# A change to a kernel

A Trainium2 kernel in Tile. Each change is traced through the code before it is run; then its result is given, and at the end why.

## The inputs

From the reference program:

~~~python
kernel_name = 'mk_seq_postln_d4_jaxref_r8_78e143'
~~~

The reference program's inputs, by name, type and shape:

~~~text
L0_attn_x: float32 [1, 1024, 256]
L0_attn_Wq: float32 [256, 2048]
L0_attn_Wk: float32 [256, 512]
L0_attn_Wv: float32 [256, 512]
L0_attn_Wo: float32 [2048, 256]
L0_attn_lam: float32 [16]
L0_ffn_Wr: float32 [256, 8]
L0_ffn_Wg: float32 [8, 256, 256]
L0_ffn_Wu: float32 [8, 256, 256]
L0_ffn_Wd: float32 [8, 256, 256]
L1_attn_Wq: float32 [256, 2048]
L1_attn_bq: float32 [2048]
L1_attn_Wk: float32 [256, 2048]
L1_attn_bk: float32 [2048]
L1_attn_Wv: float32 [256, 2048]
L1_attn_bv: float32 [2048]
L1_attn_Wo: float32 [2048, 256]
L1_attn_bo: float32 [256]
L1_ffn_w_gate_up: float32 [2048, 256]
L1_ffn_w_proj: float32 [256, 1024]
L2_attn_W_qkv: float32 [768, 256]
L2_attn_W_proj: float32 [256, 256]
L2_ffn_gate_W_packed: int32 [2048, 128]
L2_ffn_gate_scales: float32 [2048, 8]
L2_ffn_up_W_packed: int32 [2048, 128]
L2_ffn_up_scales: float32 [2048, 8]
L2_ffn_down_W_packed: int32 [256, 1024]
L2_ffn_down_scales: float32 [256, 64]
L3_attn_Wq: float32 [2048, 256]
L3_attn_Wk: float32 [512, 256]
L3_attn_Wv: float32 [512, 256]
L3_attn_Wo: float32 [256, 2048]
L3_attn_q_scale: float32 [128]
L3_attn_k_scale: float32 [128]
L3_ffn_router_w: float32 [64, 256]
L3_ffn_gate_up_proj: float32 [64, 128, 256]
L3_ffn_down_proj: float32 [64, 256, 64]
L3_ffn_shared_gate_w: float32 [64, 256]
L3_ffn_shared_up_w: float32 [64, 256]
L3_ffn_shared_down_w: float32 [256, 64]
L3_ffn_shared_expert_gate_w: float32 [1, 256]
~~~

## The kernel

This version passes the check below. Parts that the changes do not touch are left out, as marked.

~~~python
import math
from contextlib import ExitStack, contextmanager
import ml_dtypes
import numpy as np
import concourse.bass as bass
import concourse.tile as tile
from concourse import mybir
from concourse._compat import with_exitstack
from concourse.masks import make_causal_mask, make_identity
F32 = mybir.dt.float32
F32R = mybir.dt.float32r
BF16 = mybir.dt.bfloat16
# ... lines 13 to 17 left out
P = 128
T = 1024
NT = T // P
D = 256
NC = D // P
HALF = 512
PAD = 64
NEG = -1e30
LN_EPS = 1e-5
class Kit:
    def __init__(self, ctx, tc):
        self.tc, self.nc = tc, tc.nc
        self.count = 0
        sizes = {
            "const": 1, "state": 1, "w": 10, "st": 16,
        }
        self.pools = {
            n: ctx.enter_context(tc.tile_pool(name=n, bufs=b)) for n, b in sizes.items()
        }
        self.later = []
        self.pools["dram"] = ctx.enter_context(
            tc.tile_pool(name="dram", bufs=1, space=bass.MemoryType.DRAM)
        )
        self.constants()
    @contextmanager
    def scope(self, wide=2, **sizes):
# ... lines 44 to 58 left out
    def tile(self, pool, shape, dtype=F32, tag=None, bufs=None):
        self.count += 1
        tag = tag or pool
        return self.pools[pool].tile(
            list(shape), dtype, tag=tag, name=f"{tag}_{self.count}", bufs=bufs
        )
    def wide(self):
        return self.tile("wide", [P, 2 * HALF])
    def bank(self):
        return self.tile("bank", [P, HALF])
# ... lines 69 to 76 left out
    def constants(self):
        nc = self.nc
        def const(tag, shape, dtype=F32):
            return self.tile("const", shape, dtype, tag)
        self.ident = const("ident", [P, P])
# ... lines 82 to 87 stand in the diff
        nc.gpsimd.memset(self.blocks, 0.0)
        for h in (0, 64):
            nc.gpsimd.memset(self.blocks[h : h + 64, h : h + 64], 1.0)
        iota = const("iota_i", [P, 8], I32)
        nc.gpsimd.iota(iota, pattern=[[1, 8]], base=0, channel_multiplier=0)
        self.iota8 = const("iota", [P, 8])
        nc.gpsimd.tensor_copy(self.iota8, iota)
        self.minus_half = const("minus_half", [P, 1])
        nc.gpsimd.memset(self.minus_half, -0.5)
        self.eps = {}
        for e in (LN_EPS, float(np.finfo(np.float32).eps), 1e-6, 128e-6):
            self.eps[e] = const(f"eps{len(self.eps)}", [P, 1])
# ... lines 100 to 117 left out
    def project_rows(self, out, weight, lo, n=P):
# ... lines 119 to 123 left out
        ps = self.bank()
# ... lines 125 to 131 left out
        ps = ps.rearrange("p (c n) -> p c n", c=NC)
# ... lines 133 to 140 left out
        for half in range(2):
            self.norm_half(half)
    def norm_half(self, half):
        tiles = range(4 * half, 4 * half + 4)
# ... lines 145 to 158 left out
    def power(self, v, n, eps, scale=1.0, tag=None):
        r = self.tile("st", [P, n], tag=tag, bufs=tag and 4)
        self.nc.vector.tensor_scalar(r, v, scale, eps, ALU.mult, ALU.add)
        self.nc.gpsimd.tensor_tensor(r, r, self.minus_half.to_broadcast([P, n]), ALU.pow)
        return r
    def rsqrt(self, v, n, eps, scale=1.0, tag=None):
        r = self.tile("st", [P, n], tag=tag, bufs=tag and 4)
        self.nc.scalar.activation(r, v, AF.Sqrt, bias=self.eps[eps], scale=scale)
        self.nc.vector.reciprocal(r, r)
        return r
    def gather(self, out, source, index):
        self.nc.gpsimd.indirect_dma_start(
            out=out, out_offset=None, in_=source,
            in_offset=bass.IndirectOffsetOnAxis(ap=index, axis=0),
# ... lines 173 to 183 stand in the diff
        if scale is not None:
            nc.gpsimd.tensor_tensor(low, top, scale, ALU.mult)
            top = low
        probs = self.tile("p4", [P, 2 * HALF])
        nc.scalar.activation(
            probs[:, :n], scores[:, :n], AF.Exp, bias=top,
            scale=1.0 if scale is None else scale, accum_out=total,
        )
        return probs, total
# ... lines 193 to 237 stand in the diff
        held = {}
        def add_up(i, half):
# ... lines 240 to 246 stand in the diff
                    acc[m][:, half * HALF : (half + 1) * HALF],
                    lhsT=down[:, m * P : (m + 1) * P], rhs=h, start=i == 0, stop=i == count - 1,
                )
        for i in range(count + self.LAG):
# ... lines 251 to 258 stand in the diff
                add_up(i - self.LAG, 1)
        self.add_ffn(acc, 1)
    def add_ffn(self, acc, half, scale=None):
        nc = self.nc
        yT = [self.tile("p4", [P, HALF]) for _ in range(NC)]
        cols = slice(half * HALF, (half + 1) * HALF)
        for m in range(NC):
            (nc.scalar.copy if m else nc.vector.tensor_copy)(yT[m], acc[m][:, cols])
        for t in range(4 * half, 4 * half + 4):
            ps = self.bank()[:, :D]
            for m in range(NC):
                nc.tensor.transpose(
                    ps[:, m * P : (m + 1) * P], yT[m][:, t % 4 * P : (t % 4 + 1) * P], self.ident
                )
            if scale is None:
# ... lines 274 to 280 left out
    def transpose_comb(self, parts, combT, t):
        n = combT.shape[0]
        ps = self.bank()[:n, : 2 * P]
        for i in range(2):
            self.nc.tensor.transpose(
                ps[:, i * P : (i + 1) * P], parts[:, i].rearrange("p s e -> p (s e)"), self.ident
            )
        self.nc.vector.tensor_copy(combT[:, t * P : (t + 2) * P], ps)
    def split3(self, parts, x, shape):
        nc = self.nc
        short = self.tile("st", shape, BF16, tag="short", bufs=2)
        for i in range(2):
            nc.vector.tensor_copy(short, x)
            nc.vector.tensor_copy(parts[i], short)
            nc.vector.tensor_tensor(parts[2], x, short, ALU.subtract)
            x = parts[2]
    def selector(self, n):
        t = self.tile("st", [3 * n, n], BF16, tag=f"select{n}", bufs=1)
        for i in range(3):
            cols = self.ident[: 3 * n, i * n : (i + 1) * n]
            if i == 0:
                self.nc.gpsimd.tensor_copy(t, cols)
# ... lines 303 to 327 stand in the diff
        self.k.catch_up()
# ... lines 329 to 342 stand in the diff
            if measure is not None:
                return measure
            self.rest.pop(0)
    def reach(self, pairs):
        while self.pairs < pairs:
            self.left -= self.step()
# ... lines 349 to 354 stand in the diff
                self.left -= measure
# ... lines 356 to 361 stand in the diff
    nc = k.nc
    k.near, k.near_first = (k.tile("mask", [P, 2, P], BF16, tag=n) for n in ("near", "near_first"))
    mask = k.tile("mask", [P, P])
    for h in range(2):
        rows = slice(h * 64, h * 64 + 64)
        nc.gpsimd.memset(mask, 0.0)
        for first in range(2):
            sides = ((h * 64 - 1, 1, -1), (PAD - h * 64, -1, 1))
            for base, step, mult in ((-PAD, 1, 0),) if first else sides:
                nc.gpsimd.affine_select(
                    out=mask, in_=mask, compare_op=ALU.is_ge, fill=NEG, base=base,
                    pattern=[[step, P]], channel_multiplier=mult,
                )
            for b in range(2):
                if first == 0:
# ... lines 377 to 379 left out
    k.same = k.tile("mask", [P, P], BF16, tag="same")
# ... lines 381 to 386 left out
def attn0(k, a):
# ... lines 388 to 410 left out
    for pair in range(2):
# ... lines 412 to 419 left out
    def rotated(weight, half, first, second, scale):
        parts = []
# ... lines 422 to 438 left out
    keys, queries = {}, {}
    def operands(g, half):
        if half == 0:
            keys[g] = [k.tile("k", [P, PAD + T]) for _ in range(2)]
# ... lines 443 to 450 left out
        for pair in range(2):
# ... lines 452 to 456 left out
    def make_values(t):
        vt = k.tile("v", [P, 512])
        ps = k.bank()
# ... lines 460 to 470 left out
    with k.in_order():
        for _ in operands(*runs[0]):
            pass
        units = [(g, t) for g in range(4) for t in range(NT)]
# ... lines 475 to 505 left out
def attn0_probs(k, t, g, queries, keys, lam):
    nc = k.nc
    sc = k.wide()
# ... lines 509 to 516 left out
    sc = sc.rearrange("p (r f b n) -> p r f b n", r=2, f=2, b=2)
# ... lines 518 to 542 left out
    by = total.rearrange("p (r f b) -> p r f b", r=2, f=2)
# ... lines 544 to 566 left out
def attn0_values(k, t, g, four, values, wo):
    nc = k.nc
    ps = k.bank()
    for i in range(4):
        nc.tensor.transpose(ps[:, i * P : (i + 1) * P], four[:, i, :], k.ident)
    pt = k.tile("pt", [P, 2, 2, P])
# ... lines 573 to 581 left out
    oT = k.tile("ot", [P, 4, 2, 64])
# ... lines 583 to 600 left out
def ffn0(k, a):
    nc = k.nc
    blocks = 2 * T // P + 7
# ... lines 604 to 611 left out
    for half in range(2):
# ... lines 613 to 624 left out
    before, all_ones = (k.tile("route", [P, P], BF16, tag=n, bufs=1) for n in ("before", "ones"))
# ... lines 626 to 638 left out
    ps = k.bank()[:, : NT * 8].rearrange("p (t e) -> p t e", t=NT)
# ... lines 640 to 674 left out
    for i, by in enumerate((1, 2, 4)):
# ... lines 676 to 679 left out
    at = k.tile("route", [P, NT, 8], tag="at", bufs=1)
# ... lines 681 to 687 left out
    slot = small([P, 2 * NT])
    nc.vector.tensor_reduce(slot, mine.rearrange("p k t e -> p (k t) e"), axis=AX.X, op=ALU.add)
    slots = k.tile("const", [P, 2 * NT], I32, tag="slots")
# ... lines 691 to 712 left out
    ps = k.bank()[:, : 2 * blocks].rearrange("p (i b) -> p i b", i=2)
# ... lines 714 to 731 left out
    prob = k.tile("const", [P, 2, NT], tag="prob")
# ... lines 733 to 743 left out
        ps = k.bank()[:, :D]
# ... lines 745 to 747 left out
    def turned(b):
# ... lines 749 to 752 left out
        ps, x = k.bank(), xTs.pop(b)
# ... lines 754 to 768 left out
        ps = k.bank()[:, :D]
# ... lines 770 to 777 left out
    with k.in_order():
        turned(0)
        for b in range(blocks + 2):
# ... lines 781 to 784 left out
            if 0 <= b - 1 < blocks:
                turned_hidden(b - 1)
            if 0 <= b - 2 < blocks:
                down(b - 2)
            tile_, late = divmod(b - 1, 2)
            if 0 <= tile_ < len(ternary_tiles):
                next(ternary_tiles[tile_], None)
                if not late and tile_ + 2 < len(ternary_tiles):
                    next(ternary_tiles[tile_ + 2])
    k.moe = results, slots, prob
def spread(k, select, combT, half):
    by = k.bank()[: select.shape[1]]
    k.nc.tensor.matmul(
        by, lhsT=select, rhs=combT[:, half * HALF : (half + 1) * HALF], start=True, stop=True
    )
# ... lines 800 to 806 stand in the diff
        nc.sync.dma_start(out=t, in_=a[f"L1_attn_{n}"])
    scaled_bq = k.tile("const", [P, 16], tag="scaled_bq")
    nc.vector.tensor_scalar(scaled_bq, bq, scale, None, ALU.mult)
    wq, ws, queries, keys, values = [], {}, {}, {}, {}
    def load(g):
        cols = slice(g * 512, (g + 1) * 512)
        ws[g] = []
        for n in ("L1_attn_Wk", "L1_attn_Wv"):
            ws[g].append(
# ... lines 816 to 818 left out
        ws[g].append(
# ... lines 820 to 829 left out
    for _ in load(0):
        pass
    bo = k.tile("bv", [P, D], tag="bo", bufs=1)
# ... lines 833 to 836 left out
        ps = k.bank()[:, :256]
        k.project(ps, lambda c: wq[j // 4][:, c, (j % 4) * P : (j % 4 + 1) * P], g * 256, 256)
        out = queries[g].rearrange("p h (t j) -> p h t j", j=16)[:, :, :, j]
        ps = ps.rearrange("p (h t) -> p h t", h=4)
        nc.scalar.activation(out, ps, AF.Identity, bias=scaled_bq[:, j : j + 1], scale=scale)
    def make_keys(g, h, half):
        if half == 0:
            keys[g, h] = k.tile("k", [P, T])
        ps, at = k.bank(), 4 * g + h
        k.project(ps, lambda c: ws[g][0][:, c, h * P : (h + 1) * P], half * HALF, HALF)
        nc.scalar.activation(
            keys[g, h][:, half * HALF : (half + 1) * HALF], ps, AF.Identity,
            bias=bk[:, at : at + 1],
        )
    def make_values(g, t):
        vt = values[g, t] = k.tile("v", [P, 512])
        ps = k.bank()
        k.project_rows(ps, lambda c: ws[g][1][:, c, :], t * P)
        nc.scalar.copy(vt, ps)
    pieces = []
    for g in range(4):
        pieces += [(make_queries, g, j) for j in range(16)]
        pieces += [(make_keys, g, 0, 0)]
        pieces += [(make_values, g, t) for t in range(4)]
        pieces += [(make_keys, g, *at) for at in ((0, 1), (1, 0), (1, 1))]
        pieces += [(make_values, g, t) for t in range(4, 8)]
        pieces += [(make_keys, g, h, half) for h in (2, 3) for half in range(2)]
    done = set()
    def project_next():
        piece = pieces.pop(0)
        piece[0](*piece[1:])
        done.add(piece)
        return 512 * COLUMN if piece[0] is make_queries else 1024 * COLUMN
    def before_values(g, t):
        return 16 * g if t >= 4 else 16 * (g - 1)
    def ensure(*piece):
        while piece not in done:
            kind, g = pieces[0][:2]
            if kind is make_values:
                pipe.reach(before_values(*pieces[0][1:]))
            pipe.left -= project_next()
    def more():
        if not pieces or pieces[0][1] > now[0] + 1:
            return None
        kind, g, i = pieces[0][:3]
        if kind is not make_queries and len(ws.get(g, ())) < 3:
            return None
        if kind is make_keys and 4 * g + i > 4 * now[0] + now[1] + 4:
            return None
        if kind is make_values and pipe.pairs < before_values(g, i):
            return None
        return project_next()
    units = [(g, h, half, s) for g in range(4) for h in range(4) for half in range(2) for s in range(4)]
    outs = {}
    def add_up(g, half):
        for s in range(4):
            y = k.bank()[:, :D]
            for h in range(4):
                nc.tensor.matmul(
                    y, lhsT=outs[g, h, half][:, s * P : (s + 1) * P], rhs=ws[g][2][:, h, :],
                    start=h == 0, stop=h == 3,
                )
            k.add_rows(4 * half + s, y)
# ... lines 900 to 912 stand in the diff
            outs[g, h, half] = k.tile("ot", [P, HALF])
        at = 4 * g + h
        nc.scalar.activation(
            outs[g, h, half][:, pair * 2 * P : (pair + 1) * 2 * P], out, AF.Identity,
            bias=bv[:, at : at + 1],
# ... lines 918 to 924 stand in the diff
    closing = {}
    def add_results(t):
        closing[t] = k.tile("st", [P, 4, 2], tag="stats", bufs=2)
        for j in (t, t + 1):
            for i in range(2):
                nc.vector.scalar_tensor_tensor(
                    k.x[:, j, :], gathered.pop(0), prob[:, i, j : j + 1], k.x[:, j, :],
                    ALU.mult, ALU.add,
# ... lines 933 to 935 left out
        at = t % 4
# ... lines 937 to 942 left out
    pipe = Pipe(k, 1.85, 0.36, more)
    with k.in_order(transfers=True):
        for t in range(NT):
            two = k.tile("ot", [P, 2, D])
# ... lines 947 to 957 left out
        for count, (g, h, half, s) in enumerate(units):
            now[:] = g, h
            if count == 96:
                pipe.base = 1.2
            if (h, half) == (1, 0) and g < 3:
                if s == 0:
                    loading = load(g + 1)
                next(loading, None)
            if s == 0:
                ensure(make_queries, g, 15)
                ensure(make_keys, g, h, half)
# ... lines 969 to 981 stand in the diff
        for _ in pipe.drain():
            pass
        for _ in beside:
            k.catch_up()
        k.catch_up()
def ternary(k, source, shape, out):
    nc = k.nc
    raw = k.tile("prep", shape, tag="raw", bufs=2)
# ... lines 990 to 992 left out
    size, sign, mean, over = (
        k.tile("prep", [P, HALF], BF16, tag=n, bufs=2) for n in ("size", "sign", "mean", "over")
# ... lines 995 to 998 left out
    ps = k.bank()
    nc.tensor.matmul(ps, lhsT=k.blocks, rhs=size, start=True, stop=True)
# ... lines 1001 to 1009 left out
def ffn1_weights(k, a):
    k.ternary = []
    for j in range(2):
        for n in ("gate", "up", "down"):
            k.ternary.append(k.tile("dram", [P, 2, HALF], BF16, tag=f"ternary_{n}{j}"))
# ... lines 1015 to 1025 left out
def ffn1(k, a):
    nc = k.nc
    tiles = [k.reload(t, F32R) for t in k.ternary]
    xs = [k.tile("parts", [P, NC, T], F32R) for _ in range(2)]
    for t in range(0, NT, 2):
        k.transpose_two(t, parts=xs)
    squares = k.tile("p4", [P, T])
# ... lines 1033 to 1040 left out
    def add_up(i, half):
        gate, up, down = tiles[i // 4 * 3 : i // 4 * 3 + 3]
        cols = slice(i % 4 * P, (i % 4 + 1) * P)
        down = down.rearrange("p a (b h) -> p (a b) h", b=2)[:, i % 4, :]
        g, u = k.bank(), k.bank()
        project(g, gate[:, :, cols], half * HALF)
        project(u, up[:, :, cols], half * HALF)
        s, h, square = (k.tile("t2", [P, HALF]) for _ in range(3))
        nc.scalar.activation(s, g, AF.Silu)
        nc.vector.tensor_tensor(h, s, u, ALU.mult)
        parts = [k.tile("t2", [P, HALF], F32R) for _ in range(2)]
        k.split2(h, *parts)
        total = squares[:, half * HALF : (half + 1) * HALF]
        if i == 0:
            nc.gpsimd.tensor_tensor(total, h, h, ALU.mult)
        else:
            nc.scalar.activation(square, h, AF.Square)
            nc.gpsimd.tensor_tensor(total, total, square, ALU.add)
        for m in range(NC):
            for n, part in enumerate(parts):
                nc.tensor.matmul(
                    acc[m][:, half * HALF : (half + 1) * HALF],
                    lhsT=down[:, m * P : (m + 1) * P], rhs=part,
                    start=i == n == 0, stop=i == 7 and n == 1,
                )
    def finish(half):
        ps = k.bank()[:, :4]
# ... lines 1068 to 1082 left out
def attn2(k, a):
# ... lines 1084 to 1089 left out
    odd, sides = (k.tile("const", [P, 1], tag=n) for n in ("odd", "sides"))
# ... lines 1091 to 1093 left out
    for pair in range(2):
# ... lines 1095 to 1099 left out
        ones.append(k.tile("tops", [P, P], F32R, tag=f"ones{pair}", bufs=1))
# ... lines 1101 to 1111 left out
    pick = k.tile("const", [P, P], tag="pick")
# ... lines 1113 to 1119 left out
    queries, keys = ([k.tile(n, [P, 2, T], F32R) for _ in range(4)] for n in "qk")
    ident, causal = (k.tile("tops", [P, P], BF16, tag=n, bufs=1) for n in ("ident_b", "causal_b"))
# ... lines 1122 to 1124 left out
    projected, parts, placed, whole = {}, {}, {}, set()
    def project(*what):
        n, c, half = what
# ... lines 1128 to 1131 left out
    def split_high(*what):
        parts[what] = [k.tile("parts", [P, HALF], F32R) for _ in range(2)]
# ... lines 1134 to 1146 left out
        ps = placed[n, ch, half] = k.wide().rearrange("p (i n) -> p i n", i=2)
        for pair in range(2):
# ... lines 1149 to 1167 left out
    def second_half():
        loads = []
        for c in range(2):
            for n, order in enumerate(((0, 1, 0, 1), (0, 0, 1, 1))):
# ... lines 1172 to 1175 left out
                to = k.tile("dram", [P, 4, HALF], tag=f"rows_{n}{c}")
# ... lines 1177 to 1182 left out
        for _ in range(3):
# ... lines 1184 to 1193 left out
    values = [k.tile("v", [P, 4, 16, 32]) for _ in range(2)]
# ... lines 1195 to 1209 left out
    def maxima(ch, half, top):
        assert (ch, half) in ready
        for s in range(4):
            b = 4 * half + s
            for pair in range(2):
                to = top[:, s, 2 * pair :: 64]
                st = k.tile("st", [P, 2, 2]) if half else None
                for i, lo in enumerate((0, HALF)[: half + 1]):
                    n = min(HALF, (b + 1) * P - lo)
                    last = lo + n == (b + 1) * P
                    sc = k.wide().rearrange("p (h n) -> p h n", h=2)
# ... lines 1221 to 1227 left out
                    for h in range(2 if last else 0):
                        nc.tensor.matmul(
                            sc[:, h, n - P : n], lhsT=ident, rhs=causal, start=False, stop=True,
                            skip_group_check=True,
# ... lines 1232 to 1239 left out
        both = top.rearrange("p s (h i) -> p s h i", h=2)
        for pair in range(2):
            nc.vector.tensor_copy(both[:, :, :, 2 * pair + 1], both[:, :, :, 2 * pair])
        ps = k.wide()[:, :HALF]
        for s in range(4):
            nc.tensor.transpose(ps[:, s * P : (s + 1) * P], top[:, s, :], k.ident)
        high = k.tile("parts", [P, HALF], F32R, tag="high", bufs=1)
        tall = k.tile("parts", [P, HALF], F32R, tag="tall", bufs=2)
        nc.scalar.activation(high, ps, AF.Copy, scale=sides)
        nc.vector.scalar_tensor_tensor(tall, ps, odd, high.bitcast(F32), ALU.mult, ALU.add)
        found[ch, half] = tall
    def attend(ch, half, out):
        def apply(b, pt):
            lo = max(0, b - 4 * half) * P
            for j in range(4):
                nc.tensor.matmul(
                    out[rows(j), lo:], lhsT=values[b // 4][:, b % 4, 4 * ch + j, :],
                    rhs=pt[:, j, lo:], start=b == 0, stop=b == 4 * half + 3,
                )
        before = None
        for b in range(4 * half + 4):
            diag = b - 4 * half
            lo = max(0, diag) * P
            pt = k.tile("pt", [P, 4, HALF])
            for pair in range(2):
                sc = k.wide().rearrange("p (h n) -> p h n", h=2)
                for h in range(2):
                    nc.tensor.matmul(
                        sc[:, h, lo:], lhsT=keys[ch][rows(h, 64), pair, b * P : (b + 1) * P],
                        rhs=queries[ch][rows(h, 64), pair, half * HALF + lo : (half + 1) * HALF],
                        start=True, stop=False, skip_group_check=True,
                    )
                for h in range(2):
                    nc.tensor.matmul(
                        sc[:, h, lo:], lhsT=ones[pair][rows(h, 64), :],
                        rhs=found[ch, half][rows(h, 64), lo:], start=False, stop=True,
                        skip_group_check=True,
                    )
                two = pt[:, 2 * pair : 2 * pair + 2, :]
                nc.scalar.activation(two[:, :, lo:], sc[:, :, lo:], AF.Exp)
                if diag >= 0:
                    part = two[:, :, lo : lo + P]
                    nc.gpsimd.affine_select(
                        out=part, in_=part, compare_op=ALU.is_ge, fill=0.0, base=0,
                        pattern=[[0, 2], [1, P]], channel_multiplier=-1,
                    )
                yield
            if before:
                apply(*before)
            before = b, pt
        yield
        apply(*before)
    def finish(ch, half, out, outs):
        sums = k.tile("ot", [P, HALF])
        nc.scalar.copy(sums, out)
        inv = k.tile("st", [P, 16], tag="inv", bufs=2)
# ... lines 1296 to 1300 left out
        for _ in range(4):
# ... lines 1302 to 1308 left out
        for _ in range(4):
            yield
        ps = k.wide()[:, :HALF]
        nc.tensor.matmul(ps, lhsT=pick, rhs=sums, start=True, stop=True)
# ... lines 1313 to 1323 left out
        for _ in range(2):
# ... lines 1325 to 1340 left out
    def finish_last(out, outs):
        sums, inv = k.tile("ot", [P, HALF]), k.tile("ot", [P, HALF])
        outs.append(sums)
        nc.scalar.copy(sums, out)
        ps = k.bank()
        nc.tensor.matmul(ps, lhsT=pick, rhs=sums, start=True, stop=True)
# ... lines 1347 to 1355 left out
    with k.in_order():
        units = [(ch, half) for half in range(2) for ch in range(4)]
# ... lines 1358 to 1375 left out
        for _ in range(2):
# ... lines 1377 to 1395 left out
        for _ in range(3):
# ... lines 1397 to 1399 left out
        for ch, half in units:
# ... lines 1401 to 1418 left out
def ffn2_weights(k, a):
    nc = k.nc
    k.dequantized = []
    work = [(j, n) for j in range(4) for n in ("gate", "up", "down")]
    def load_codes(j, n):
        packed = k.tile("prep", [P, HALF], I32, tag="packed", bufs=1)
# ... lines 1425 to 1434 left out
    def load_scales(j, n):
        scales = k.tile("prep", [P, HALF], tag="scales", bufs=1)
        if n != "down":
            rows = a[f"L2_ffn_{n}_scales"][:, j * 512 : (j + 1) * 512]
            nc.gpsimd.dma_start(out=scales, in_=rows.unsqueeze(1).to_broadcast([8, 16, 512]))
        for i in range(2 if n == "down" else 0):
            rows = a["L2_ffn_down_scales"][(2 * j + i) * 8 : (2 * j + i + 1) * 8, :]
            nc.gpsimd.dma_start(
                out=scales[:, i * D : (i + 1) * D],
                in_=rows.unsqueeze(1).to_broadcast([8, 16, D]),
            )
        return scales
    packed = load_codes(*work[0])
    yield
    scales = load_scales(*work[0])
# ... lines 1450 to 1456 stand in the diff
            nc.vector.tensor_scalar(
                size, packed, 22 - 4 * i, 7 << 22, ALU.logical_shift_left, ALU.bitwise_and
# ... lines 1459 to 1465 left out
            if i == 1 and after:
                packed = load_codes(*after)
# ... lines 1468 to 1479 stand in the diff
            yield
def ffn2(k, a):
# ... lines 1482 to 1484 left out
    def chunks():
        for j in range(4):
            gate, up, down = (k.reload(t) for t in k.dequantized[3 * j : 3 * j + 3])
            down = down.rearrange("p i (n h) -> p i n h", n=2)
            for n in range(2):
                for i in range(2):
                    units = slice(n * 256 + i, (n + 1) * 256, 2)
                    yield (
                        P, lambda c, w=gate, s=units: w[:, c, s],
                        lambda c, w=up, s=units: w[:, c, s], down[:, i, n, :], None,
                    )
    def hidden(g, u, half, more):
        t, h = (k.tile("t2", [P, HALF]) for _ in range(2))
        nc.scalar.activation(t, g, AF.Square)
        nc.vector.tensor_scalar(t, t, 0.044715, 1.0, ALU.mult, ALU.add)
        nc.vector.tensor_tensor(t, g, t, ALU.mult)
        nc.scalar.activation(t, t, AF.Tanh, scale=0.7978845608028654)
        nc.vector.scalar_tensor_tensor(h, t, 1.0, g, ALU.add, ALU.mult)
        nc.vector.scalar_tensor_tensor(h, h, 0.5, u, ALU.mult, ALU.mult)
        return h
# ... lines 1505 to 1511 stand in the diff
    wk, wv = (
        k.weights([P, NC, 512], a[n].rearrange("(c p) f -> p c f", p=P))
# ... lines 1514 to 1516 left out
    def load(g):
        cols = slice(g * 512, (g + 1) * 512)
# ... lines 1519 to 1522 left out
        ws[g].append(
# ... lines 1524 to 1526 left out
    for _ in load(0):
        pass
# ... lines 1529 to 1533 left out
    k.combT = [k.tile("w", [99, T], BF16) for _ in range(2)]
    k.closing, stats = [], {}
    def close(t):
        at = t % 4
        rstd = k.power(stats[t // 4][:, at : at + 2, 1], 2, LN_EPS, tag="root")
# ... lines 1539 to 1544 stand in the diff
        ps = k.bank()[:, :130].rearrange("p (t e) -> p t e", t=2)
        for i in range(2):
            k.project_rows(ps[:, i, :], lambda c: wr[:, c, :], (t + i) * P)
        logits, st = ps[:, :, :64], k.tile("st", [P, 4, 2], tag="route", bufs=2)
        low, total, inv, gate = (st[:, i, :] for i in range(4))
        probs, rest = (k.tile("t2", [P, 2, 64]) for _ in range(2))
        shape = [P, 2, 64]
        nc.vector.tensor_reduce(low, logits, axis=AX.X, op=ALU.max, negate=True)
        nc.vector.tensor_tensor(probs, logits, low.unsqueeze(2).to_broadcast(shape), ALU.add)
        nc.scalar.activation(probs, probs, AF.Exp)
        nc.scalar.activation(gate, ps[:, :, 64], AF.Exp, scale=-1.0)
        yield
        nc.vector.tensor_reduce(total, probs, axis=AX.X, op=ALU.add)
        nc.vector.reciprocal(inv, total)
        nc.vector.tensor_tensor(probs, probs, inv.unsqueeze(2).to_broadcast(shape), ALU.mult)
        for i in range(2):
            top = k.tile("st", [P, 8])
            nc.vector.max(top, probs[:, i, :])
            nc.vector.match_replace(rest[:, i, :], top, probs[:, i, :], 0.0)
        yield
        nc.vector.tensor_tensor(probs, probs, rest, ALU.subtract)
        nc.vector.tensor_reduce(total, probs, axis=AX.X, op=ALU.add)
        nc.vector.reciprocal(inv, total)
        comb = k.tile("t2", [P, 2, 2, 33])
        nc.vector.tensor_tensor(
            comb[:, :, :, :32], probs.rearrange("p t (g e) -> p t g e", g=2),
            inv.unsqueeze(2).unsqueeze(3).to_broadcast([P, 2, 2, 32]), ALU.mult,
        )
# ... lines 1573 to 1583 stand in the diff
    ones = k.tile("const", [P, 32], tag="ones32")
    nc.gpsimd.memset(ones, 1.0)
    raw, total, keys, values, queries, factors = {}, {}, {}, {}, {}, {}
    def make_rows(t):
        half = t // 4
        if t % 4 == 0:
            raw[half], total[half] = k.tile("raw", [P, 4, 512]), k.tile("st", [P, 16])
        ps = k.bank()
# ... lines 1592 to 1598 stand in the diff
                accum_out=total[half][:, t % 4 * 4 + h : t % 4 * 4 + h + 1],
            )
# ... lines 1601 to 1606 left out
    def make_keys(half, h):
        if half == 0:
            keys[h] = k.tile("k", [P, T])
        ps = k.bank()
        for t in range(4):
            nc.tensor.transpose(
                ps[:, t * P : (t + 1) * P], raw[half][:, t, h * P : (h + 1) * P], k.ident
# ... lines 1614 to 1617 left out
    def make_values(t):
        vt = values[t] = k.tile("v", [P, 512])
        ps = k.bank()
        k.project_rows(ps, lambda c: wv[:, c, :], t * P)
        nc.scalar.copy(vt, ps)
    squares = {}
    def make_queries(g, half, h):
        qt = queries[g, half, h] = k.tile("q", [P, HALF])
        ps = k.bank()
        k.project(ps, lambda c: ws[g][0][:, c, h * P : (h + 1) * P], half * HALF, HALF)
        nc.scalar.activation(qt, ps, AF.Copy, scale=qs)
        squares[h] = k.tile("t2", [P, HALF])
# ... lines 1630 to 1632 left out
        ps = k.bank()
# ... lines 1634 to 1637 left out
        added[g, half] = k.tile("t2", [P, HALF], tag="sums", bufs=1)
        nc.scalar.copy(added[g, half], ps)
    def make_factors(g, half):
        sums, ps = added.pop((g, half)), k.bank()
# ... lines 1642 to 1645 left out
        factors[g, half] = k.power(ps[:, ::32], 16, 128e-6, tag="factor")
    pieces = [(make_rows, t) for t in range(4)]
# ... lines 1648 to 1660 left out
        for half in range(2):
# ... lines 1662 to 1665 left out
    def project_next():
        piece = pieces.pop(0)
        piece[0](*piece[1:])
        done.add(piece)
        return measures.get(piece[0], 1024 * COLUMN)
    def ensure(*piece):
        while piece not in done:
            pipe.left -= project_next()
    def more():
        if not pieces or pieces[0][1:] in summed:
            return None
        if pieces[0][0] is make_sums:
            summed.append(pieces[0][1:])
        if pieces[0][0] in (make_queries, make_sums, make_factors):
            late = 2 * pieces[0][1] + pieces[0][2] > 2 * now[0] + now[1] // 4 + 2
            if late or pieces[0][1] not in ws:
# ... lines 1682 to 1692 stand in the diff
            outs[g, b] = k.tile("ot", [P, HALF])
        oT = outs[g, b]
# ... lines 1695 to 1701 stand in the diff
        if g == 3:
            if b % 4 == 0:
                stats[b // 4] = k.tile("st", [P, 4, 2], tag="stats", bufs=2)
            k.add_stats(b, stats[b // 4])
            if b % 2:
# ... lines 1707 to 1713 stand in the diff
                now[:] = g, b
                if g < 3:
                    if b == 0:
                        loading = load(g + 1)
                    if b in (1, 3):
                        next(loading)
                ensure(make_factors, g, b // 4)
# ... lines 1721 to 1734 stand in the diff
        for _ in pipe.drain():
            close_on()
def ffn3(k, a):
# ... lines 1738 to 1760 left out
    def hidden(g, u, half, p):
        n = g.shape[0]
        group, at = (1, 32) if n == 64 else (p // 16, p % 16 * 2)
        if half == 0:
            chosen[p] = k.tile("t2", [99, n], BF16, tag="t1", bufs=4)
# ... lines 1766 to 1769 left out
        by = spread(k, chosen[p], k.combT[group], half)
        s, h = (k.tile("t2", [P, HALF])[:n] for _ in range(2))
# ... lines 1772 to 1775 left out
    k.ffn(chunks(), 33, hidden, (step for steps in k.closing for step in steps))
STAGES = (attn0, ffn0, attn1, ffn1, attn2, ffn2, attn3, ffn3)
# ... lines 1778 to 1784 stand in the diff
    attn3: dict(q=12, k=4, v=8, pt=2, p4=2, turned=2, ot=3, t2=4, raw=2),
    ffn3: dict(p4=4, t2=8),
}
@with_exitstack
def four_layers(ctx: ExitStack, tc: tile.TileContext, a, out):
# ... lines 1790 to 1792 left out
    for stage in STAGES:
        with k.scope(**SCOPES[stage]):
            mine = {attn1: (), ffn1: (), ffn2: (), attn2: (0, 2), ffn3: ()}
# ... lines 1796 to 1800 left out
    for half in range(2):
# ... lines 1802 to 1805 left out
def rope_tables():
    inv = (1.0 / 10000.0 ** (np.arange(0, 128, 2, dtype=np.float32) / np.float32(128))).astype(
# ... lines 1808 to 1862 left out
~~~

## The check

Each version is built for the chip and then run in the instruction-level simulator with its race detector on. The run must end, and the outputs must be finite and agree with the reference within bounds. A version can fail by a data race, a semaphore race, a deadlock, NaN or inf, wrong values, a read of memory that it has not written, or a refusal by the build. The simulator fills memory that was never written with NaN and refuses most reads of bytes that still belong to an earlier tile. Tile gives a tile its slot at its first write; tiles of one tag take their slots in the order in which the code first writes them, while other ready work may be reordered; a deadlock over slots is found when the kernel is built.

## Change 1, to the kernel above

~~~diff
--- before.py
+++ after.py
@@ -82,6 +82,11 @@
         make_identity(nc, self.ident)
         self.causal = const("causal", [P, P])
         make_causal_mask(nc, self.causal, mask_val=NEG)
+        self.short_ident, self.short_causal = (
+            const(n, [P, P], BF16) for n in ("short_ident", "short_causal")
+        )
+        nc.gpsimd.tensor_copy(self.short_ident, self.ident)
+        nc.gpsimd.tensor_copy(self.short_causal, self.causal)
         self.ones = const("ones", [P, 1])
         nc.gpsimd.memset(self.ones, 1.0)
         self.blocks = const("blocks", [P, P], BF16)
@@ -173,11 +178,12 @@
         )
     def add_rows(self, t, y):
         self.nc.vector.tensor_tensor(self.x[:, t, :], y, self.x[:, t, :], ALU.add)
-    def exp_scores(self, scores, n, scale=None):
+    def exp_scores(self, scores, n, scale=None, masked=False):
         nc = self.nc
-        nc.vector.tensor_tensor(
-            scores[:, n - P : n], scores[:, n - P : n], self.causal, ALU.add
-        )
+        if not masked:
+            nc.vector.tensor_tensor(
+                scores[:, n - P : n], scores[:, n - P : n], self.causal, ALU.add
+            )
         st = self.tile("st", [P, 3])
         top, total, low = (st[:, i : i + 1] for i in range(3))
         nc.vector.tensor_reduce(top, scores[:, :n], axis=AX.X, op=ALU.max, negate=True)
@@ -193,45 +199,21 @@
     def norm_probs(self, probs, n, total):
         self.nc.vector.reciprocal(total, total)
         self.nc.gpsimd.tensor_scalar(probs[:, :n], probs[:, :n], total, 1.0, ALU.mult, ALU.mult)
-    def turn_probs(self, probs, blocks, pt, slot, both):
-        nc = self.nc
-        n = blocks * P
-        if not both or slot == 0:
-            self.turned = self.tile("turned", [P, (1 + both) * 2 * HALF])
-        squares = self.turned[:, : (1 + both) * n].rearrange(
-            "p (b s k q) -> p s b k q", b=4, s=1 + both, q=32
-        )
-        nc.vector.transpose(
-            squares[:, slot if both else 0],
-            probs[:, :n].rearrange("p (k i b) -> p b k i", b=4, i=32),
-        )
-        if both and slot == 0:
-            return
-        slots = slice(0, 2) if both else slice(slot, slot + 1)
-        for a in range(4):
-            nc.sync.dma_start(
-                out=pt.rearrange("p (s a) r -> p a s r", a=4)[:, a, slots, : n // 4],
-                in_=self.turned[a * 32 : a * 32 + 32, : (1 + both) * n].rearrange(
-                    "i (b s r) -> i b s r", b=4, s=1 + both
-                ),
-            )
-    def probs_tile(self, blocks):
-        n = min(n for n in self.pt_bufs if n >= blocks)
-        return self.tile("pt", [P, 8, n * 32], tag=f"pt{n}", bufs=self.pt_bufs[n])
-    def values(self, out, value, pt, b, last, first=0):
-        self.nc.tensor.matmul(
-            out[:, first * P :].rearrange("p (s q) -> p s q", q=32), lhsT=value,
-            rhs=pt[:, first * 4 :, b * 32 : b * 32 + 32], start=b == 0, stop=last,
-        )
-    def scores(self, query, key, n):
+    def scores(self, query, key, n, masked=False):
         s = self.wide()
         for lo in range(0, n, HALF):
             m = min(HALF, n - lo)
             self.nc.tensor.matmul(
-                s[:, lo : lo + m], lhsT=query, rhs=key(lo, m), start=True, stop=True
+                s[:, lo : lo + m], lhsT=query, rhs=key(lo, m), start=True,
+                stop=not masked or lo + m < n, skip_group_check=masked,
+            )
+        if masked:
+            self.nc.tensor.matmul(
+                s[:, n - P : n], lhsT=self.short_ident, rhs=self.short_causal, start=False,
+                stop=True, skip_group_check=True,
             )
         return s
-    LAG = 2
+    LAG = 3
     def ffn(self, chunks, count, hidden, before=iter(())):
         nc = self.nc
         acc = [self.wide() for _ in range(NC)]
@@ -240,7 +222,9 @@
             size, gate, up, down, more = held[i] if half == 0 else held.pop(i)
             g, u = self.bank()[:size], self.bank()[:size]
             self.project(g, gate, half * HALF, HALF)
+            next(before, None)
             self.project(u, up, half * HALF, HALF)
+            next(before, None)
             h = hidden(g, u, half, more)
             for m in range(NC):
                 nc.tensor.matmul(
@@ -251,8 +235,9 @@
             if i < count:
                 held[i] = next(chunks)
                 add_up(i, 0)
-            for _ in before:
-                pass
+            if i == self.LAG - 1:
+                for _ in before:
+                    pass
             if i == count - 1:
                 self.add_ffn(acc, 0)
             if i >= self.LAG:
@@ -303,25 +288,79 @@
             else:
                 self.nc.gpsimd.tensor_tensor(t, t, cols, ALU.add)
         return t
+class Pair:
+    def __init__(self, k, blocks, on_pe=False):
+        self.k, self.blocks, self.on_pe = k, blocks, on_pe
+        self.width = 32 * sum(blocks)
+        n = min(n for n in k.pt_bufs if n >= sum(blocks))
+        self.pt = k.tile("pt", [P, 4, n * 32], tag=f"pt{n}", bufs=k.pt_bufs[n])
+    def columns(self, slot):
+        lo = 32 * self.blocks[0] if slot else 0
+        return slice(lo, lo + 32 * self.blocks[slot])
+    def turn(self, probs, slot):
+        k, n = self.k, self.blocks[slot] * P
+        if slot == 0:
+            self.turned = k.tile("turned", [P, k.turned])[:, : 4 * self.width]
+        squares = self.turned.rearrange("p (b r) -> p b r", b=4)[:, :, self.columns(slot)]
+        k.nc.vector.transpose(
+            squares.rearrange("p b (k q) -> p b k q", q=32),
+            probs[:, :n].rearrange("p (k i b) -> p b k i", b=4, i=32),
+        )
+        if slot == 1:
+            for a in range(4):
+                k.nc.sync.dma_start(
+                    out=self.pt[:, a, : self.width],
+                    in_=self.turned[a * 32 : a * 32 + 32, :].rearrange("i (b r) -> i b r", b=4),
+                )
+    def turn_on_pe(self, probs, slot):
+        k, blocks = self.k, self.blocks[slot]
+        to = self.pt[:, :, self.columns(slot)].rearrange("p a (k q) -> p k a q", q=32)
+        for lo in range(0, blocks, 4):
+            m = min(4, blocks - lo)
+            ps = k.bank()[:, : m * P]
+            for i in range(m):
+                k.nc.tensor.transpose(
+                    ps[:, i * P : (i + 1) * P], probs[:, (lo + i) * P : (lo + i + 1) * P], k.ident
+                )
+            k.nc.scalar.copy(
+                to[:, lo : lo + m], ps.rearrange("p (k a q) -> p k a q", a=4, q=32)
+            )
+            yield m * 0.13
+    def values(self, out, value, b, last):
+        first = b >= self.blocks[0]
+        lo = 32 * self.blocks[0] if first else 0
+        rhs = self.pt[:, :, lo + b * 32 : lo + b * 32 + 32]
+        if not first:
+            rhs = self.pt[:, :, : 64 * self.blocks[0]].rearrange("p a (s r) -> p s a r", s=2)
+            rhs = rhs[:, :, :, b * 32 : b * 32 + 32]
+        out = out[:, P:] if first else out
+        self.k.nc.tensor.matmul(
+            out.rearrange("p (a q) -> p a q", q=32) if first
+            else out.rearrange("p (s a q) -> p s a q", s=2, q=32),
+            lhsT=value, rhs=rhs, start=b == 0, stop=last,
+        )
 COLUMN = 1 / 600
 class Pipe:
     LAG = 5
-    def __init__(self, k, base, slope, more, both=False):
-        self.k, self.base, self.slope, self.more, self.both = k, base, slope, more, both
+    def __init__(self, k, base, slope, more):
+        self.k, self.base, self.slope, self.more = k, base, slope, more
         self.pairs = 0
         self.soon = []
+        self.turning = []
         self.first, self.rest, self.queued, self.left = None, [], [], 0.0
     def then(self, steps):
         self.queued.append([self.LAG, steps])
-    def unit(self, query, key, blocks, pt, slot, scale=None):
+    def unit(self, query, key, blocks, pair, slot, scale=None, masked=False):
         k = self.k
         before = self.norm()
-        sc = k.scores(query, key, blocks * P)
-        probs, inv = k.exp_scores(sc, blocks * P, scale)
-        self.first = (probs, blocks * P, inv, pt, slot)
+        sc = k.scores(query, key, blocks * P, masked)
+        probs, inv = k.exp_scores(sc, blocks * P, scale, masked)
+        self.first = (probs, blocks * P, inv, pair, slot)
         self.turn(before)
         self.left = max(self.left, -self.base) + self.base + (self.slope - P * COLUMN) * blocks
     def norm(self):
+        while self.turning:
+            self.left -= self.turn_on()
         before, self.first = self.first, None
         if before:
             self.k.norm_probs(*before[:3])
@@ -329,14 +368,21 @@
         return before
     def turn(self, before):
         if before:
-            probs, n, _, pt, slot = before
-            self.k.turn_probs(probs, n // P, pt, slot, self.both)
-        self.rest += self.soon
-        self.soon = []
-        for q in self.queued:
-            q[0] -= 1
-        while self.queued and self.queued[0][0] <= 0:
-            self.rest.append(self.queued.pop(0)[1])
+            probs, _, _, pair, slot = before
+            if pair.on_pe:
+                self.turning.append(pair.turn_on_pe(probs, slot))
+            else:
+                pair.turn(probs, slot)
+        for waiting in self.soon, self.queued:
+            for q in waiting:
+                q[0] -= 1
+            while waiting and waiting[0][0] <= 0:
+                self.rest.append(waiting.pop(0)[1])
+    def turn_on(self):
+        measure = next(self.turning[0], None)
+        if measure is None:
+            self.turning.pop(0)
+        return measure or 0.0
     def step(self):
         while self.rest:
             measure = next(self.rest[0], None)
@@ -349,6 +395,8 @@
     def fill(self):
         while self.left > 0:
             measure = self.step() or self.more()
+            while self.turning:
+                self.left -= self.turn_on()
             if measure is None:
                 self.left = 0.0
             else:
@@ -356,6 +404,8 @@
     def drain(self):
         while self.first or self.queued or self.rest or self.soon:
             self.turn(self.norm())
+            while self.turning:
+                self.turn_on()
             while self.step():
                 yield
 def window_masks(k):
@@ -800,7 +850,7 @@
     return by
 def attn1(k, a):
     nc = k.nc
-    k.pt_bufs = {4: 2, 8: 2}
+    k.pt_bufs, k.turned = {7: 2, 15: 2}, 15 * P
     scale = 1.0 / math.sqrt(128)
     bq, bk, bv = (k.tile("const", [P, 16], tag=n) for n in ("bq", "bk", "bv"))
     for n, t in (("bq", bq), ("bk", bk), ("bv", bv)):
@@ -900,13 +950,13 @@
             if g == 0:
                 k.add_rows(4 * half + s, bo)
             yield 4 * D * COLUMN
-    def attend(g, h, half, pair, pt):
+    def attend(g, h, half, pair, units):
         count = 4 * half + 2 * pair + 2
         ensure(make_values, g, count - 1)
         out = k.bank()[:, : 2 * P]
         for b in range(count):
             last = b == count - 1
-            k.values(out, values[g, b][:, h * P : (h + 1) * P], pt, b, last, int(last))
+            units.values(out, values[g, b][:, h * P : (h + 1) * P], b, last)
             if b % 4 == 3 and not last:
                 yield 8 * P * COLUMN
         if pair == 0:
@@ -918,7 +968,7 @@
         )
         pipe.pairs += 1
         if (h, pair) == (3, 1):
-            pipe.soon.append(add_up(g, half))
+            pipe.soon.append([2, add_up(g, half)])
         yield ((count - 1) % 4 * 2 + 1) * P * COLUMN
     results, slots, prob = k.moe
     gathered = []
@@ -969,13 +1019,14 @@
             blocks = 4 * half + s + 1
             if s % 2 == 0:
                 pipe.reach(count // 2 - 3)
-                pt = k.probs_tile(blocks + 1)
+                pair = Pair(k, (blocks, blocks + 1), on_pe=(g, h) == (3, 3))
             pipe.unit(
                 queries[g][:, h, (blocks - 1) * P : blocks * P],
-                lambda lo, n: keys[g, h][:, lo : lo + n], blocks, pt, s % 2,
+                lambda lo, n: keys[g, h][:, lo : lo + n], blocks, pair, s % 2,
+                masked=g == 3,
             )
             if s % 2:
-                pipe.then(attend(g, h, half, s // 2, pt))
+                pipe.then(attend(g, h, half, s // 2, pair))
             pipe.fill()
             for _ in range(2 if count % 4 == 3 else 1):
                 next(beside, None)
@@ -1450,7 +1501,6 @@
     yield
     for at, (j, n) in enumerate(work):
         after = work[at + 1] if at + 1 < len(work) else None
-        out = k.tile("prep", [P, 2, HALF], tag="decoded", bufs=1)
         k.dequantized.append(k.tile("dram", [P, 2, HALF], tag=f"decoded_{n}{j}"))
         for i in range(2):
             size, sign = (k.tile("prep", [P, HALF], I32, tag=t, bufs=1) for t in ("size", "sign"))
@@ -1468,12 +1518,13 @@
             yield
             value = sign.bitcast(F32)
             nc.vector.tensor_scalar(value, size.bitcast(F32), 2.0**126, None, ALU.mult)
-            def scaled(i=i, value=value, out=out, scales=scales):
-                nc.gpsimd.tensor_tensor(out[:, i, :], value, scales, ALU.mult)
+            out = k.tile("prep", [P, HALF], tag="decoded", bufs=1)
+            def scaled(value=value, out=out, scales=scales):
+                nc.gpsimd.tensor_tensor(out, value, scales, ALU.mult)
             k.later.append(scaled)
             yield
             yield
-            nc.gpsimd.dma_start(out=k.dequantized[-1][:, i, :], in_=out[:, i, :])
+            nc.gpsimd.dma_start(out=k.dequantized[-1][:, i, :], in_=out)
             if i == 1 and after:
                 yield
                 scales = load_scales(*after)
@@ -1505,7 +1556,7 @@
     k.ffn(chunks(), 16, hidden)
 def attn3(k, a):
     nc = k.nc
-    k.pt_bufs = {8: 4}
+    k.pt_bufs, k.turned = {16: 4}, 16 * P
     qs, ks = (k.tile("const", [P, 1], tag=n) for n in ("qs", "ks"))
     nc.sync.dma_start(out=qs, in_=a["L3_attn_q_scale"])
     nc.sync.dma_start(out=ks, in_=a["L3_attn_k_scale"])
@@ -1539,6 +1590,7 @@
         yield
         for i in range(2):
             k.norm_tile(t + i, stats[t // 4], rstd[:, i : i + 1])
+        yield
         yield
         k.transpose_two(t)
         yield
@@ -1573,11 +1625,15 @@
         nc.gpsimd.memset(comb[:, :, 0, 32], 0.0)
         nc.vector.tensor_scalar(gate, gate, 1.0, None, ALU.add)
         nc.vector.reciprocal(comb[:, :, 1, 32], gate)
+        parts = [k.tile("t2", [P, 2, 3, 33]) for _ in range(2)]
         for group in range(2):
             yield
-            parts = k.tile("t2", [P, 2, 3, 33])
-            k.split3([parts[:, :, i, :] for i in range(3)], comb[:, :, group, :], [P, 2, 33])
-            k.transpose_comb(parts, k.combT[group], t)
+            k.split3(
+                [parts[group][:, :, i, :] for i in range(3)], comb[:, :, group, :], [P, 2, 33]
+            )
+        for group in range(2):
+            yield
+            k.transpose_comb(parts[group], k.combT[group], t)
     def close_on():
         if k.closing and next(k.closing[0], k) is k:
             k.closing.pop(0)
@@ -1592,7 +1648,7 @@
         k.project_rows(ps, lambda c: wk[:, c, :], t * P)
         rows = raw[half][:, t % 4, :]
         nc.scalar.copy(rows, ps)
-        waste = k.tile("t2", [P, P], tag="waste", bufs=2)
+        waste = k.tile("t2", [P, P], tag="waste", bufs=1)
         for h in range(4):
             nc.scalar.activation(
                 waste, rows[:, h * P : (h + 1) * P], AF.Square,
@@ -1682,11 +1738,11 @@
                 return None
         return project_next()
     outs = {}
-    def attend(g, b, pair, pt):
+    def attend(g, b, pair, units):
         ensure(make_values, b)
         out = k.bank()[:, : 2 * P]
         for i in range(b + 1):
-            k.values(out, values[i][:, g * P : (g + 1) * P], pt, i, i == b)
+            units.values(out, values[i][:, g * P : (g + 1) * P], i, i == b)
             if i % 4 == 3 and i < b:
                 yield 8 * P * COLUMN
         if pair == 0:
@@ -1695,7 +1751,7 @@
         nc.scalar.copy(oT[:, pair * 2 * P : (pair + 1) * 2 * P], out)
         pipe.pairs += 1
         if pair:
-            pipe.soon.append(add_up(g, b, oT))
+            pipe.soon.append([2, add_up(g, b, oT)])
         yield (b % 4 + 1) * 2 * P * COLUMN
     def add_up(g, b, oT):
         project_heads(k, b, oT, ws[g][1])
@@ -1707,7 +1763,7 @@
                 k.closing.append(close(b - 1))
         yield 4 * D * COLUMN
     now, summed = [0, 0], []
-    pipe = Pipe(k, 1.5, 0.36, more, both=True)
+    pipe = Pipe(k, 1.5, 0.36, more)
     with k.in_order(transfers=True):
         for g in range(4):
             for b in range(NT):
@@ -1721,14 +1777,14 @@
                 for h in range(4):
                     if h % 2 == 0:
                         pipe.reach((8 * g + b) * 2 + h // 2 - 3)
-                        pt = k.probs_tile(b + 1)
+                        pair = Pair(k, (b + 1, b + 1), on_pe=(g, h) == (3, 2))
                     pipe.unit(
                         queries[g, b // 4, h][:, b % 4 * P : (b % 4 + 1) * P],
-                        lambda lo, n: keys[g][:, lo : lo + n], b + 1, pt, h % 2,
-                        factors[g, b // 4][:, b % 4 * 4 + h : b % 4 * 4 + h + 1],
+                        lambda lo, n: keys[g][:, lo : lo + n], b + 1, pair, h % 2,
+                        factors[g, b // 4][:, b % 4 * 4 + h : b % 4 * 4 + h + 1], g == 3,
                     )
                     if h % 2:
-                        pipe.then(attend(g, b, h // 2, pt))
+                        pipe.then(attend(g, b, h // 2, pair))
                     close_on()
                     summed.clear()
                     pipe.fill()
@@ -1778,7 +1834,7 @@
 SCOPES = {
     attn0: dict(wide=2, mask=1, rope=1, k=4, v=16, q=4, t=4, e=3, diff=4, pt=3, ot=3),
     ffn0: dict(wide=0, gu=1, wd=1, route=8, rows=6, xT=3, s=3, h=3, hT=3, y=4, prep=1),
-    attn1: dict(q=2, k=5, v=12, pt=2, p4=2, turned=2, ot=7, bv=1, prep=1),
+    attn1: dict(q=2, k=5, v=12, pt=2, p4=2, turned=2, ot=6, bv=1, prep=1),
     ffn1: dict(p4=4, t2=15, parts=2),
     attn2: dict(wide=3, q=4, k=4, v=2, pt=3, ot=6, tops=2, parts=6),
     ffn2: dict(p4=3, t2=8),
~~~

### Trace

**Step 1. Hunks.**
- `constants`: bf16 `short_ident` and `short_causal`, copied on GpSimd.
- `exp_scores` and `scores`: `masked` moves the causal add into a matmul on the `wide` PSUM tile.
- `turn_probs`, `probs_tile` and `values` are replaced by `Pair`; tags `pt{n}` and `turned` get new shapes.
- `ffn`: `LAG` 3; `before` is stepped inside `add_up` and drained at `i == LAG - 1`.
- `Pipe`: a `turning` list; `soon` entries wait 2 turns.
- `attn1`: `pt7`/`pt15`, `on_pe` for (3,3), masked for g=3, `ot` 7 to 6.
- `ffn2_weights`: one `decoded` tile per `i`.
- `attn3`: `pt16`, an extra yield, both `parts` tiles live, `waste` bufs 1, `on_pe` for (3,2), masked for g=3.

**Step 2. Masked scores.** The constants are written before any stage; -1e30 is finite in bf16. For n=128 one matmul with start writes columns 0:128 and the mask adds onto them. For n=640, lo=0 starts bank 0, lo=512 starts bank 1, and the mask hits 512:640. For n=1024 it hits 896:1024. The Trainium skill, "PSUM — Partial Sum Buffer", states that a start clears only its own bank's bits and sets those it writes, so the mask accumulates. `ident.T @ causal` equals `causal`.

**Step 3. Pair layout.** Old `turned` order was (b, s, k, q) and old `pt` order (s, a, r); new is `turned` (b, [s r]) and `pt[:, a, :width]`. In attn1 the block sums are 3, 7, 11, 15, giving pt7, pt7, pt15, pt15; 4·width is at most 1920 = 15·P. In attn3 the largest sum is 16, so 2048. Both slots fill all of `width` before the DMA at slot 1.

Do PE and DMA paths agree? The DMA folds source (i, b) into partition 4i+b, and the source key is `(k i b)` = 4i+b inside block k, so the partition is the key. Query is 32a+q. The PE transpose gives partition = key, columns (a q). The layouts match.

`values` for blocks (3,4): the view has r=96, slot 1 begins at 96, b=0..2 cover both slots; b=3 reads 192:224 of width 224 into `out[:, P:]`, accumulating on bits set at b=0. For (7,8) b=7 reads 448:480. In attn3 `first` never holds. Every read lies inside written columns.

**Step 4. Slots of `pt`.** `reach(count // 2 - 3)` finishes pairs up to p-4. In attn1 the tag order per head is 7, 7, 15, 15 with 2 bufs, so pair p reuses the slot of p-4. In attn3 four bufs give the same distance. `turning` is emptied in `norm`, `fill` and `drain`, long before the 5-turn lag releases `attend`. The wait is on work already issued.

**Step 5. attn1 `ot`, now 6.** Do six slots hold the outs while `add_up` is late? Number units within g as c = 8h+4·half+s. An `attend` queued after unit c enters `rest` at turn c+5. Outs are allocated in the order (0,0),(0,1),…,(3,0),(3,1), each at its pair 0.
- After (2,1) six outs are live: h=0..2, both halves. None is released until `add_up(g, 0)`.
- (3,0) is a seventh allocation, first written by the activation in `attend(g,3,0,0)`.
- `add_up(g, 0)` reads `outs[g, h, 0]` for h=0..3, so each y needs (3,0) itself.

For out (0,0) to be released, its reads for s=0..3 must all finish. Each s accumulates h=0..3 on PE, and h=3 needs out (3,0), which needs a slot. The s=1 read of (0,0) is issued after the s=0, h=3 matmul inside `k.in_order`.

**Step 6. Checking that count against the old constant.** The old value 7 must cover eight outs per g. Live at (3,0): seven. At (3,1) pair 0, an eighth is needed, so `add_up(g,0)` must come first. In the old code `soon` moved to `rest` at the next turn, ahead of the queued entry: attend c=27 enters at turn 32, attend c=29 at turn 34, `add_up` at 33 or 34 ahead of it. So 7 was exactly the peak, provided all `ot` tiles share the tag. The printed line `k.tile("ot", [P, HALF])` passes no tag, so the tag is "ot" with the pool's count from `SCOPES`. The count agrees with 7.

**Step 7. Can reordering free a slot with 6?** Setting queue order aside, the h=0 reads of all four s would have to run before any h=3 matmul. That needs four `y` banks open at once, plus the `out` bank of `attend(g,3,0,0)`, whose evacuation is the blocked activation. With `wide=2` taking four banks, at most four remain for `bank`; the scope lines that set the count are left out. Bank tiles are first written in code order, so `out` holds one bank from before any `y`, and attend pair 1's `out` also precedes them and holds another, since its activation writes the same slotless tile. At most two banks remain for four `y` groups, none of which can close. Outs (1,0), (2,0) are stuck the same way, and the half-1 outs wait on `add_up(g,1)`, later still. No slot is released: the cycle closes already at g=0, on every schedule.

**Step 8. The `soon` delay.** With `[2, add_up]`, attend c=27 finishing in turn 32 puts `add_up` into `rest` at turn 34, still before the queued c=29 because `soon` is walked first. If it finishes in turn 33, `add_up` follows c=29, which would need eight slots. This only deepens the shortage of step 7.

**Step 9. ffn and `close`.** `close` now has more steps; two per `add_up` run during half 0, and the remainder drains at i=2, before `add_up(0, 1)` at i=3. Whether half-0 tiles can still be in `k.closing` at that time depends on lines left out. `t2` in attn3 has 4 bufs: `probs`, `rest`, `comb`, `parts[0]`, `parts[1]` are five tiles, but `rest` and `probs` are dead once `comb` is written, so `parts[1]` can take one of their slots. Weight slots under `LAG` 3 depend on chunk code partly left out.

**Step 10. The rest.** `decoded` with one buf: `scaled` writes it, the DMA reads it, the next tile waits on that DMA; this requires `catch_up` after `k.later.append(scaled)` and before the DMA, as `norm` provides. `waste` is write-only, so one buf only serialises ScalarE writes.

**Step 11. Weighing.** Masking, layouts and `pt` slots close. The `ot` shortage is structural: seven outs must be live when `outs[g, 3, 0]` is written, six slots exist, and the releasing `add_up` needs the seventh. Slot deadlocks are found at build, ahead of any simulated fault. The forecast is a deadlock over `ot` slots in attn1.

Verdict before the run: it deadlocks (chance of passing: 7 in 100).

### Result

The version deadlocked.

~~~text
DeadlockException: Deadlock detected!
Tile ot_1120_4729 (needed by I-4730, InstActivation from kernel.py::965) is waiting for a slot of tag 'ot' of pool 'ot_831' (bufs=6); all of that tag's slots are held by ot_1001_4318, ot_1037_4443, ot_1059_4529, ot_1097_4648, ot_940_4122, ot_974_4227.
Tile wide_1133_4776 (needed by I-4777, InstMatmult from kernel.py::206) is waiting for a slot of tag 'wide' of pool 'wide_831' (bufs=2); all of that tag's slots are held by wide_1123_4740, wide_1128_4754.
If the tiles on a line above must be live at the same time, raise bufs= for their tag or give some of them another tag.
  line 1915, in kernel: with tile.TileContext(nc) as tc:
~~~

## Trying a fix

Steps 5 to 7 found it: `ot_1120_4729` is the seventh out, the six named holders wait for `add_up`, and `wide_1133_4776` likely waits behind the blocked activation. Step 8's two-turn delay raises the peak to eight, so `ot=8`; `turned=1` pays for it, protecting a likely tight SBUF.

~~~diff
--- before.py
+++ after.py
@@ -1835,5 +1835,5 @@
     attn0: dict(wide=2, mask=1, rope=1, k=4, v=16, q=4, t=4, e=3, diff=4, pt=3, ot=3),
     ffn0: dict(wide=0, gu=1, wd=1, route=8, rows=6, xT=3, s=3, h=3, hT=3, y=4, prep=1),
-    attn1: dict(q=2, k=5, v=12, pt=2, p4=2, turned=2, ot=6, bv=1, prep=1),
+    attn1: dict(q=2, k=5, v=12, pt=2, p4=2, turned=1, ot=8, bv=1, prep=1),
     ffn1: dict(p4=4, t2=15, parts=2),
     attn2: dict(wide=3, q=4, k=4, v=2, pt=3, ot=6, tops=2, parts=6),
~~~

Eight outs exist before `add_up(g, 0)` at the latest, and it enters `rest` ahead of the next group's first attend, so no ninth is needed. Two more `ot` slots cost 4096 bytes per partition; one `turned` slot fewer returns 7680. Each pair's four DMAs precede the next pair's first transpose in the code, so one `turned` slot cannot close a cycle. Hidden faults may remain in the later stages, chiefly `LAG = 3` weight slots and `attn3`. Chance of passing: 71 in 100.

The patched version passed the check.

The run confirms that `ot=8` with one `turned` slot removes the deadlock; the patched version was not run on a chip. "raises the peak to eight" is too strong: step 8 needs it only if attend c=27 finishes late. The tight SBUF is a guess at left-out lines, so `turned=1` is unproven. It gives up overlap between one pair's DMAs and the next pair's transposes. `[1, add_up(g, half)]` with `ot=7`, `turned=1` kept, is another place.

## Why change 1 failed

The build's message states the deciding rule: tiles of one tag that must be live together need as many `bufs`. Here `add_up` goes over the same four outs once for each `s`, with its matmuls in order, so it releases none of them before the last one is written. Before the change, seven slots and a `soon` list that entered `rest` at the next turn, ahead of `queued`, protected these same lines.

On a chip. The build stops while the instructions are being ordered, so no program exists and nothing reaches a chip.

The trace in hindsight. The forecast before the first run was right, and step 5 decided it. Step 7 rested on left-out scope lines for the bank count; the message needs no such count. Step 8's doubt, that `[2, add_up(g, half)]` could demand eight slots, is not settled by the patched version, since that supplies eight. That version also keeps `LAG = 3`, the new `close` steps and the single `decoded` buffer, so the open doubts of steps 9 and 10 close in the simulator.

To carry over. When a change lowers a tag's `bufs` or moves the reader that releases its tiles later, count the tiles of that tag written before the first one can be released. If the releasing reader goes over several tiles of the tag more than once, in order, count the last of those among the live ones.
